# A change to a kernel

A Trainium2 kernel in raw Bass. Each change is traced through the code before it is run; then its result is given, and at the end why.

## The inputs

The reference program's inputs, by name, type and shape:

~~~text
L0_attn_x: float32 [8, 512, 512]
L0_attn_Wq: float32 [512, 2048]
L0_attn_Wk: float32 [512, 2048]
L0_attn_Wv: float32 [512, 2048]
L0_attn_Wg: float32 [512, 48]
L0_attn_Wo: float32 [2048, 512]
L0_ffn_W_r: float32 [512, 1]
L0_ffn_b_r: float32 [1]
L0_ffn_W1: float32 [512, 2048]
L0_ffn_b1: float32 [2048]
L0_ffn_W2: float32 [2048, 512]
L0_ffn_b2: float32 [512]
L0_ffn_position_ids: int32 [4, 1024]
L0_ffn_cache_position: int32 [1024]
~~~

## The kernel

This version passes the check below. Parts that the changes do not touch are left out, as marked.

~~~python
import numpy as np
import concourse.bass as bass
from concourse import mybir
from concourse.alu_op_type import AluOpType as ALU
B, N, D = 8, 512, 512
H, HD = 16, 128
BS = 64
NB = N // BS
WIN = 64
DFF = 4 * 512
KTOP = int(0.125 * 1024)
EPS = 1e-5
NEG = -1e30
P = 128
T = N // P
C = D // P
# ... lines 17 to 23 left out
PTOFF = [0, 512, 896, 1152]
PTQ0 = [0, 128, 256, 256]
PTW = 1408
def consts():
# ... lines 28 to 35 left out
    ident = np.eye(P)
    causal = np.where(p[None, :] <= p[:, None], 0.0, NEG)
# ... lines 38 to 43 left out
    before = np.where(p[:, None] < p[None, :], 1.0, 0.0)
    slot = np.broadcast_to(p[None, :], (P, P))
    ones = np.ones((P, P))
    misc = np.concatenate([x.reshape(P, -1) for x in (ident, causal, window, cmask, some)], 1)
    late = np.concatenate([before, slot, ones], 1)
    return rope.reshape(P, -1).astype(np.float32), misc.astype(np.float32), late.astype(np.float32)
MISC = {}
_at = 0
for _n, _w in (("ident", P), ("causal", P), ("window", P + WIN), ("cmask", T * NB), ("some", T)):
    MISC[_n] = (_at, _at + _w)
    _at += _w
MISCW = _at
class Region:
    def __init__(self, nc, at):
        self.nc, self.at = nc, at
    def __call__(self, name, shape, dt=F32):
        n = 4 if dt != BF16 else 2
        for s in shape[1:]:
            n *= s
        t = self.nc.alloc_sbuf_tensor_at(name, shape, dt, offset=self.at)
        self.at += -(-n // 32) * 32
        return t
def f32(ap):
    return ap.bitcast(F32)
def build(nc, x, wq, wk, wv, wg, wo, wr, br, w1, b1, w2, b2, rope_d, misc_d, late_d, out):
    keep = Region(nc, -(-nc.sbuf_base // 32) * 32)
    misc = keep("misc", [P, MISCW])
    ident_b = keep("ident_b", [P, P], BF16)
    causal_b = keep("causal_b", [P, P], BF16)
    rows_at = keep.at
    gates = keep("gates", [P, H * B, 3, T])
    xt_hi = keep("xt_hi", [P, B, C, N], F32R)
    xt_lo = keep("xt_lo", [P, B, C, N], F32R)
    phase = keep.at
    banks = [nc.alloc_psum_tensor(f"bank{i}", [P, 512], F32) for i in range(8)]
    o_dram = nc.dram_tensor("o_scratch", [H * B, P, N], F32, kind="Internal").ap()
    def m(name):
        a, b = MISC[name]
        return misc[:, a:b]
    normalise(nc, phase, banks, misc, m, ident_b, causal_b, gates, xt_hi, xt_lo, x, wg, misc_d)
    attend(nc, phase, banks, m, ident_b, causal_b, gates, xt_hi, xt_lo, wq, wk, wv, rope_d, o_dram)
    feed_forward(nc, rows_at, banks, m, o_dram, late_d, x, wo, wr, br, w1, b1, w2, b2, out)
def normalise(nc, phase, banks, misc, m, ident_b, causal_b, gates, xt_hi, xt_lo, x, wg, misc_d):
    r = Region(nc, phase)
    gates_v = gates[:].rearrange("p (h b) r t -> p h b r t", b=B)
    xin = r("xin", [P, 2, T, D])
    z = r("z", [P, T, D])
    stats = r("stats", [P, T, 6])
    mv = r("mv", [P, T, 2])
    ve = r("ve", [P, T])
    sd = r("sd", [P, T])
    y = r("y", [P, T])
    yy = r("yy", [P, T])
    ge = r("ge", [P, N])
    gs = r("gs", [P, T, 3 * H])
    wg_raw = r("wg_raw", [P, C, P])
    wg_hi = r("wg_hi", [P, C, P], F32R)
    wg_lo = r("wg_lo", [P, C, P], F32R)
    S = nc.alloc_semaphore
    misc_loaded, wg_zeroed, wg_loaded = S("misc_loaded"), S("wg_zeroed"), S("wg_loaded")
    x_loaded = [S("x_loaded0"), S("x_loaded1")]
    wg_split, masks_ready = S("wg_split"), S("masks_ready")
    stat_step, sd_ready, z_ready, xt_transposed = S("stat_step"), S("sd_ready"), S("z_ready"), S("xt_transposed")
# ... lines 107 to 170 stand in the diff
                                                gs[:, t:t + 1].rearrange("p o (r h) -> p o r h", r=3),
                                                1.0, None, ALU.mult).then_inc(g_step, 1)
                    dve.wait_ge(g_step, b * NG + T + 2)
# ... lines 174 to 213 stand in the diff
    w_raw = [r(f"w_raw{k}", [P, C, HD]) for k in range(3)]
    w_hi = [r(f"w_hi{k}", [P, C, HD], F32R) for k in range(3)]
    w_lo = [r(f"w_lo{k}", [P, C, HD], F32R) for k in range(3)]
    s_full = [r(f"s_full{k}", [P, N]) for k in range(2)]
    s_swap = [r(f"s_swap{k}", [P, N]) for k in range(2)]
    qk_hi = [r(f"qk_hi{k}", [P, N], F32R) for k in range(2)]
    qk_lo = [r(f"qk_lo{k}", [P, N], F32R) for k in range(2)]
    cosed = [r(f"cosed{k}", [P, N]) for k in range(2)]
    vt = r("vt", [P, N])
    v_hi = r("v_hi", [P, T, HD], F32R)
    v_lo = r("v_lo", [P, T, HD], F32R)
    e1 = r("e1", [P, E1W])
    e2 = r("e2", [P, T, P + WIN])
    pt_hi = r("pt_hi", [P, PTW], F32R)
    pt_lo = r("pt_lo", [P, PTW], F32R)
    o_sb = r("o_sb", [P, N])
    neg1 = r("neg1", [P, T])
    max2 = r("max2", [P, T])
    neg2 = r("neg2", [P, T])
    sc = r("sc", [P, T, NB])
    sc2 = r("sc2", [P, T, NB])
    mc = r("mc", [P, T])
    sums = r("sums", [P, 3, T])
    coef = r("coef", [P, 3, T])
    cb = r("cb", [P, T, NB])
    assert r.at <= nc.sbuf_usable_end, r.at
    S = nc.alloc_semaphore
    rope_loaded = S("rope_loaded")
    w_loaded = [S(f"w{k}_loaded") for k in range(3)]
    w_split = [S(f"w{k}_split") for k in range(3)]
    projected = [S(f"{k}_projected") for k in "qkv"]
    evacuated = [S(f"{k}_evacuated") for k in "qkv"]
    swapped = [S("q_swapped"), S("k_swapped")]
    cos_done = [S("q_cos"), S("k_cos")]
    sin_done = [S("q_sin"), S("k_sin")]
    roped = [S("q_roped"), S("k_roped")]
    hi_done = [S("q_hi_done"), S("k_hi_done")]
    lo_done = [S("q_lo_done"), S("k_lo_done")]
    v_transposed, v_hi_done, v_lo_done = S("v_transposed"), S("v_hi_done"), S("v_lo_done")
    scores_ready, negmax, window_masked, negmax2 = S("scores_ready"), S("negmax"), S("window_masked"), S("negmax2")
    cmp_step, exp_cmp, exp_full, exp_win = S("cmp_step"), S("exp_cmp"), S("exp_full"), S("exp_win")
    win_step = S("win_step")
    mixed, probs_ready = S("mixed"), S("probs_ready")
    pt_ready, pt_hi_done, pt_lo_done = S("pt_ready"), S("pt_hi_done"), S("pt_lo_done")
    out_ready, out_evacuated, out_slot_free, zeros_set = S("out_ready"), S("out_evacuated"), S("out_slot_free"), S("zeros_set")
    NC = T + 3 + 4
    w_dram = [w.rearrange("(c p) n -> p c n", p=P) for w in (wq, wk, wv)]
    QB = [4, 5, 5]
    def steps(eng, body, start=lambda h: None):
        start(0)
        body(0, 0, True, False, False, False)
        body(1, 1, True, True, False, False)
        with eng.Fori(2, B - 1) as b:
            body(b, b, True, True, True, False)
        with eng.Fori(1, H) as h:
            body(h * B - 1, B - 1, True, True, True, h)
            start(h)
            with eng.Fori(0, B - 1) as b:
                body(h * B + b, b, True, True, True, False)
        body(H * B - 1, B - 1, True, True, True, False)
        body(H * B, None, False, True, True, False)
        body(H * B + 1, None, False, False, True, False)
    with nc.Block() as block:
        @block.sync
        def _(sp):
            def load_weights(h):
                for k in range(3):
                    if not isinstance(h, int):
                        sp.wait_ge(w_split[k], h * 2)
                    sp.dma_start(w_raw[k][:], w_dram[k][:, :, bass.ds(h * HD, HD)]).then_inc(w_loaded[k], 16)
# ... lines 284 to 287 left out
            def body(u, b, project, score, end, split):
                if split is not False:
                    load_weights(split)
                if project:
                    swap(u, 0)
                    swap(u, 1)
                if end:
                    sp.wait_ge(out_evacuated, u)
                    sp.dma_start(o_dram[bass.ds(u - 2, 1)].rearrange("o p n -> p (o n)"), o_sb[:]).then_inc(out_slot_free, 16)
            load_weights(0)
            sp.dma_start(rope[:].rearrange("p a n -> p (a n)"), rope_d).then_inc(rope_loaded, 16)
            steps(sp, body)
            sp.wait_ge(out_slot_free, 16 + 16 * H * B)
        @block.gpsimd
        def _(pool):
            def turn_cos(u, k):
                pool.wait_ge(evacuated[k], u + 1)
                nc.gpsimd.tensor_tensor(cosed[k][:], s_full[k][:], rope[:, 0, :], ALU.mult).then_inc(cos_done[k], 1)
            def turn_sin(u, k):
                pool.wait_ge(swapped[k], u * 32 + 32)
                nc.gpsimd.tensor_tensor(s_swap[k][:], s_swap[k][:], rope[:, 1, :], ALU.mult).then_inc(sin_done[k], 1)
                pool.wait_ge(cos_done[k], u + 1)
                pool.wait_ge(sin_done[k], u + 1)
                nc.gpsimd.tensor_tensor(s_full[k][:], cosed[k][:], s_swap[k][:], ALU.add).then_inc(roped[k], 1)
            def low(u, k):
                pool.wait_ge(hi_done[k], u + 1)
                nc.gpsimd.tensor_tensor(qk_lo[k][:], s_full[k][:], f32(qk_hi[k][:]), ALU.subtract).then_inc(lo_done[k], 1)
            def body(u, b, project, score, end, split):
                if project:
                    for part in (turn_cos, turn_sin, low):
                        for k in range(2):
                            part(u, k)
# ... lines 320 to 322 left out
            steps(pool, body)
        @block.tensor
        def _(pe):
            head = [0]
            def project_one(u, b, k, h2):
                n = 0
                for c in range(C):
                    for w, v in ((w_hi, xt_hi), (w_hi, xt_lo), (w_lo, xt_hi)):
                        last = nc.tensor.matmul(banks[QB[k]][:, :], w[k][:, c, :], v[:, bass.ds(b, 1), c, :],
                                                start=(n == 0), stop=(n == 3 * C - 1))
                        n += 1
                last.then_inc(projected[k], 1)
            def body(u, b, project, score, end, split):
                first = isinstance(u, int) and u < 1
# ... lines 337 to 343 left out
                if score:
                    pe.wait_ge(lo_done[0], u)
                    pe.wait_ge(lo_done[1], u)
                    for t in range(T):
# ... lines 348 to 352 left out
                        nc.tensor.matmul(banks[t][:, t * P:(t + 1) * P], ident_b[:], causal_b[:], start=False, stop=True,
                                         skip_group_check=True).then_inc(scores_ready, 1)
                if end:
# ... lines 356 to 360 left out
                    for bank, js in ((6, (0,)), (7, (1,)), (4, (2, 3))):
                        at = 0
                        for j in js:
                            for t in range(j, T):
                                last = nc.tensor.transpose(banks[bank][:, at:at + P],
                                                           e1[:, E1OFF[t] + j * P:E1OFF[t] + (j + 1) * P], m("ident"))
                                at += P
                        last.then_inc(pt_ready, 1)
# ... lines 369 to 372 left out
                if score:
# ... lines 374 to 376 left out
                    for t in range(T):
                        last = nc.tensor.transpose(banks[7][:, t * P:(t + 1) * P], vt[:, t * P:(t + 1) * P], m("ident"))
                    last.then_inc(v_transposed, 1)
                if end:
                    n = 0
                    for j in range(T):
# ... lines 383 to 386 left out
                        for v, p in ((v_hi, pt_hi), (v_hi, pt_lo), (v_lo, pt_hi)):
                            last = nc.tensor.matmul(banks[6][:, PTQ0[j]:N], v[:, j, :], p[:, PTOFF[j]:PTOFF[j] + w],
                                                    start=(n == 0), stop=(n == 3 * T - 1), skip_group_check=True)
                            n += 1
                    last.then_inc(out_ready, 1)
# ... lines 392 to 394 left out
            steps(pe, body, start)
        @block.scalar
        def _(act):
            def evacuate(u, k):
                act.wait_ge(projected[k], u + 1)
                if k < 2 and not (isinstance(u, int) and u == 0):
                    act.wait_ge(lo_done[k], u)
                nc.scalar.activation((s_full[0], s_full[1], vt)[k][:], banks[QB[k]][:, :], ACT.Copy, scale=(HD ** -0.5 if k == 0 else 1.0))\
                    .then_inc(evacuated[k], 1)
            def split_weights(h, k):
                act.wait_ge(w_loaded[k], h * 16 + 16)
                if not isinstance(h, int):
                    act.wait_ge(projected[k], h * B)
                nc.scalar.activation(w_hi[k][:], w_raw[k][:], ACT.Copy).then_inc(w_split[k], 1)
            def high(u, k):
                act.wait_ge(roped[k], u + 1)
                nc.scalar.activation(qk_hi[k][:], s_full[k][:], ACT.Copy).then_inc(hi_done[k], 1)
            def body(u, b, project, score, end, split):
                for k in range(2):
                    if project:
                        evacuate(u, k)
                    if split is not False:
                        split_weights(split, k)
                if end:
                    for g in range(3):
                        w = (512, 384, 384)[g]
                        act.wait_ge(pt_ready, (u - 2) * 3 + g + 1)
                        if g < 2:
                            nc.scalar.activation(pt_hi[:, PTOFF[g]:PTOFF[g] + w], banks[6 + g][:, 0:w], ACT.Copy).then_inc(pt_hi_done, 1)
                        else:
                            nc.scalar.activation(pt_hi[:, PTOFF[2]:PTOFF[2] + 256], banks[4][:, 0:256], ACT.Copy)
                            nc.scalar.activation(pt_hi[:, PTW - P:PTW], banks[4][:, 256:384], ACT.Copy).then_inc(pt_hi_done, 1)
                if score:
                    for t in range(T):
                        w = (t + 1) * P
                        act.wait_ge(negmax, (u - 1) * T + t + 1)
                        nc.scalar.activation(e1[:, E1OFF[t]:E1OFF[t] + w], banks[t][:, 0:w], ACT.Exp, bias=neg1[:, t:t + 1],
                                             accum_out=sums[:, 1, t:t + 1]).then_inc(exp_full, 1)
                if project:
                    high(u, 0)
                    high(u, 1)
                    if score:
                        act.wait_ge(v_transposed, u)
                    evacuate(u, 2)
                if score:
                    act.wait_ge(negmax2, u)
                    for t in range(T):
                        lo = WIN if t == 0 else 0
                        nc.scalar.activation(e2[:, t, lo:], e2[:, t, lo:], ACT.Exp, bias=neg2[:, t:t + 1],
                                             accum_out=sums[:, 2, t:t + 1]).then_inc(exp_win, 1)
                        if t == 1:
                            act.wait_ge(cmp_step, (u - 1) * NC + T + 3)
                            nc.scalar.activation(sc[:], sc2[:], ACT.Exp).then_inc(exp_cmp, 1)
                if end:
                    act.wait_ge(out_ready, u - 1)
                    act.wait_ge(out_slot_free, (u - 2) * 16 + 16)
                    nc.scalar.activation(o_sb[:], banks[6][:, :], ACT.Copy).then_inc(out_evacuated, 1)
                if score:
                    act.wait_ge(v_transposed, u)
                    nc.scalar.activation(v_hi[:].rearrange("p t d -> p (t d)"), banks[7][:, :], ACT.Copy).then_inc(v_hi_done, 1)
                if split is not False:
                    split_weights(split, 2)
            for k in range(3):
                split_weights(0, k)
            steps(act, body)
        @block.vector
        def _(dve):
            def split_weights(h, k):
                dve.wait_ge(w_split[k], h * 2 + 1)
                nc.vector.tensor_tensor(w_lo[k][:], w_raw[k][:], f32(w_hi[k][:]), ALU.subtract).then_inc(w_split[k], 1)
            def mix(t):
                nb = 2 * (t + 1)
                e = e1[:, E1OFF[t]:E1OFF[t] + nb * BS].rearrange("p (n s) -> p n s", s=BS)
                nc.vector.scalar_tensor_tensor(out=e, in0=e, scalar=coef[:, 1, t:t + 1],
                                               in1=cb[:, t, 0:nb].rearrange("p (n o) -> p n o", o=1).to_broadcast([P, nb, BS]),
                                               op0=ALU.mult, op1=ALU.add).then_inc(mixed, 1)
            def mix_window(v, t):
# ... lines 472 to 474 left out
                nc.vector.scalar_tensor_tensor(out=e, in0=e2[:, t, lo:], scalar=coef[:, 2, t:t + 1], in1=e,
                                               op0=ALU.mult, op1=ALU.add).then_inc(probs_ready, 1)
            def body(u, b, project, score, end, split):
# ... lines 478 to 483 left out
                if end:
                    for g in range(3):
                        w = (512, 384, 384)[g]
                        dve.wait_ge(pt_hi_done, (u - 2) * 3 + g + 1)
                        if g < 2:
                            nc.vector.tensor_tensor(pt_lo[:, PTOFF[g]:PTOFF[g] + w], banks[6 + g][:, 0:w],
                                                    f32(pt_hi[:, PTOFF[g]:PTOFF[g] + w]), ALU.subtract).then_inc(pt_lo_done, 1)
                        else:
                            nc.vector.tensor_tensor(pt_lo[:, PTOFF[2]:PTOFF[2] + 256], banks[4][:, 0:256],
                                                    f32(pt_hi[:, PTOFF[2]:PTOFF[2] + 256]), ALU.subtract)
                            nc.vector.tensor_tensor(pt_lo[:, PTW - P:PTW], banks[4][:, 256:384],
                                                    f32(pt_hi[:, PTW - P:PTW]), ALU.subtract).then_inc(pt_lo_done, 1)
                if split is not False:
                    split_weights(split, 0)
                    split_weights(split, 1)
                if score:
                    for t in range(T):
# ... lines 501 to 506 left out
                        nc.vector.tensor_tensor_reduce(out=e2[:, t, lo:], in0=banks[t][:, k0:(t + 1) * P],
                                                       in1=m("window")[:, lo:], scale=1.0, scalar=-3e38, op0=ALU.add, op1=ALU.max,
                                                       accum_out=max2[:, t:t + 1]).then_inc(window_masked, 1)
                    dve.wait_ge(window_masked, v * T + T)
                    nc.vector.tensor_scalar(neg2[:], max2[:], -1.0, None, ALU.mult).then_inc(negmax2, 1)
                    dve.wait_ge(cmp_step, v * NC + T)
                    nc.vector.scalar_tensor_tensor(out=sc2[:], in0=sc[:], scalar=1.0 / BS,
                                                   in1=m("cmask").rearrange("p (t n) -> p t n", n=NB),
                                                   op0=ALU.mult, op1=ALU.add).then_inc(cmp_step, 1)
                    dve.wait_ge(cmp_step, v * NC + T + 1)
                    nc.vector.reduce_max(mc[:], sc2[:], AX.X).then_inc(cmp_step, 1)
                if score:
                    dve.wait_ge(cmp_step, v * NC + T + 2)
                    nc.vector.tensor_tensor(sc2[:], sc2[:], mc[:].rearrange("p (t o) -> p t o", o=1).to_broadcast([P, T, NB]),
                                            ALU.subtract).then_inc(cmp_step, 1)
# ... lines 522 to 524 left out
                    nc.vector.reciprocal(coef[:, 0:2], sums[:, 0:2]).then_inc(cmp_step, 1)
                    dve.wait_ge(cmp_step, v * NC + T + 5)
                    nc.vector.tensor_tensor(coef[:, 0:2], coef[:, 0:2], gates[:, bass.ds(v, 1), 0:2].rearrange("p o r t -> p (o r) t"),
                                            ALU.mult).then_inc(cmp_step, 1)
                    dve.wait_ge(cmp_step, v * NC + T + 6)
                    nc.vector.tensor_tensor(cb[:], sc[:], coef[:, 0, :].rearrange("p (t o) -> p t o", o=1).to_broadcast([P, T, NB]),
                                            ALU.mult).then_inc(cmp_step, 1)
                    dve.wait_ge(cmp_step, v * NC + T + 7)
                    for t in range(T):
                        mix(t)
                        if t == 0:
                            dve.wait_ge(v_hi_done, v + 1)
                            nc.vector.tensor_tensor(v_lo[:].rearrange("p t d -> p (t d)"), banks[7][:, :],
                                                            f32(v_hi[:].rearrange("p t d -> p (t d)")), ALU.subtract).then_inc(v_lo_done, 1)
                        if t == 1:
                            dve.wait_ge(exp_win, v * T + T)
                            nc.vector.reciprocal(coef[:, 2], sums[:, 2]).then_inc(win_step, 1)
                        if t == 2:
                            dve.wait_ge(win_step, v * 2 + 1)
                            nc.vector.tensor_tensor(coef[:, 2], coef[:, 2], gates[:, bass.ds(v, 1), 2].rearrange("p o t -> p (o t)"),
                                                    ALU.mult).then_inc(win_step, 1)
# ... lines 546 to 548 left out
                if split is not False:
                    split_weights(split, 2)
# ... lines 551 to 556 left out
            steps(dve, body)
def feed_forward(nc, misc_end, banks, m, o_dram, late_d, x, wo, wr, br, w1, b1, w2, b2, out):
    r = Region(nc, misc_end)
    zsel_hi = r("zsel_hi", [P, C, B * P], F32R)
    zsel_lo = r("zsel_lo", [P, C, B * P], F32R)
    place = r("place", [P, B, N], F32R)
    weight = r("weight", [P, B, T])
    base_dram = nc.dram_tensor("base_scratch", [B, P, T, D], F32, kind="Internal").ap()
    project_and_route(nc, r.at, banks, m, o_dram, late_d, x, wo, wr, br, zsel_hi, zsel_lo, place, weight, base_dram)
    experts(nc, r.at, banks, zsel_hi, zsel_lo, place, weight, base_dram, w1, b1, w2, b2, out)
def project_and_route(nc, at, banks, m, o_dram, late_d, x, wo, wr, br, zsel_hi, zsel_lo, place, weight, base_dram):
    r = Region(nc, at)
    G = 4
# ... lines 570 to 574 left out
    xin = r("xin2", [P, T, D])
# ... lines 576 to 579 left out
    before, slots, ones = (late[:, k * P:(k + 1) * P] for k in range(3))
# ... lines 581 to 584 left out
    stats, mv = r("stats2", [P, T, 6]), r("mv2", [P, T, 2])
    ve, sd, y, yy = (r(f"{k}_2", [P, T]) for k in ("ve", "sd", "y", "yy"))
    wraw, wcol, count, sel, unsel, selcum, slot_sb = (r(k, [P, T]) for k in ("wraw", "wcol", "count", "sel", "unsel", "selcum", "slot_sb"))
    assert r.at <= nc.sbuf_usable_end, r.at
    o_v = o_dram.rearrange("(h b) p n -> p h b n", b=B)
    wo_v = wo.rearrange("(k g p) d -> k p g d", p=P, g=G)
    S = nc.alloc_semaphore
# ... lines 592 to 594 left out
    x_loaded, acc_ready, x1_ready = S("x2_loaded"), S("acc_ready"), S("x1_ready")
    step, sd_ready, z2_ready = S("route_step"), S("sd2_ready"), S("z2_ready")
# ... lines 597 to 601 left out
    def batches(eng, body):
        with eng.Fori(0, B - 1) as b:
            body(b, True)
        body(B - 1, False)
    with nc.Block() as block:
        @block.sync
        def _(sp):
            def load_o(b, k):
                sp.wait_ge(lo_split, b * K + K + k - 1)
                sp.dma_start(o_raw[k % 2][:], o_v[:, k * G:(k + 1) * G, bass.ds(b, 1), :].rearrange("p g o n -> p (g o) n"))\
                    .then_inc(raw_loaded[k % 2], 16)
            def load_x(b):
                sp.wait_ge(x1_ready, b * T + 1)
                sp.dma_start(xin[:], x[bass.ds(b, 1)].rearrange("o (t p) d -> p (o t) d", p=P)).then_inc(x_loaded, 16)
            def body(b, more):
                if more:
                    for k in range(K):
                        load_o(b + 1, k)
                        if k == 1:
                            load_x(b + 1)
                sp.wait_ge(base_ready, b * T + T)
                sp.dma_start(base_dram[bass.ds(b, 1)].rearrange("o p t d -> p (o t) d"), x1[:]).then_inc(base_stored, 16)
# ... lines 624 to 633 left out
            batches(sp, body)
            sp.wait_ge(base_stored, 16 + 16 * B)
        @block.scalar
        def _(act):
            def high(b, k):
                act.wait_ge(raw_loaded[k % 2], b * 32 + (k // 2) * 16 + 48)
                act.wait_ge(chunk_used, b * K + k + 1)
                nc.scalar.activation(o_hi[k % 2][:], o_raw[k % 2][:], ACT.Copy).then_inc(hi_split, 1)
            def body(b, more):
                if more:
                    high(b + 1, 0)
                    high(b + 1, 1)
                act.wait_ge(step, b * NS + 9)
                nc.scalar.activation(sd[:], ve[:], ACT.Sqrt).then_inc(sd_ready, 1)
                if more:
                    high(b + 1, 2)
                    high(b + 1, 3)
                act.wait_ge(zsel_ready, b + 1)
                nc.scalar.activation(zsel_hi[:, :, bass.ds(b * P, P)], banks[6][:, :].rearrange("p (c s) -> p c s", c=C),
                                     ACT.Copy).then_inc(zsel_hi_done, 1)
                act.wait_ge(place_ready, b + 1)
                nc.scalar.activation(place[:, bass.ds(b, 1), :], banks[7][:, :], ACT.Copy).then_inc(place_done, 1)
            for k in range(K):
                act.wait_ge(raw_loaded[k % 2], k // 2 * 16 + 16)
                nc.scalar.activation(wo_hi[:, k * G:(k + 1) * G, :], o_raw[k % 2][:], ACT.Copy).then_inc(hi_split, 1)
            for k in range(K):
                high(0, k)
            batches(act, body)
        @block.gpsimd
        def _(pool):
            def low(b, k):
                pool.wait_ge(hi_split, b * K + K + k + 1)
                nc.gpsimd.tensor_tensor(o_lo[k % 2][:], o_raw[k % 2][:], f32(o_hi[k % 2][:]), ALU.subtract).then_inc(lo_split, 1)
            nc.gpsimd.memset(y[:], 0.0).then_inc(chunk_used, 1)
            nc.gpsimd.memset(yy[:], 0.0).then_inc(chunk_used, 1)
            nc.gpsimd.memset(sd[:], 0.0).then_inc(x1_ready, 1)
            nc.gpsimd.memset(ve[:], 0.0).then_inc(base_stored, 16)
            for k in range(K):
                pool.wait_ge(hi_split, k + 1)
                nc.gpsimd.tensor_tensor(wo_lo[:, k * G:(k + 1) * G, :], o_raw[k % 2][:], f32(wo_hi[:, k * G:(k + 1) * G, :]),
                                        ALU.subtract).then_inc(lo_split, 1)
            for k in range(K):
                low(0, k)
            with pool.Fori(0, B - 1) as b:
# ... lines 678 to 680 left out
        def _(pe):
            def chunk(b, k, first=False):
                pe.wait_ge(lo_split, b * K + K + k + 1)
                for t in range(T):
# ... lines 685 to 687 left out
                    for g in range(G):
                        for o, w in ((o_hi, wo_hi), (o_hi, wo_lo), (o_lo, wo_hi)):
                            last = nc.tensor.matmul(banks[t][:, :], o[k % 2][:, g, t * P:(t + 1) * P], w[:, k * G + g, :],
                                                    start=(k == 0 and n == 0), stop=(k == K - 1 and n == 3 * G - 1))
                            n += 1
                    if k == K - 1 and t < T - 1:
                        last.then_inc(acc_ready, 1)
                last.then_inc(chunk_used, 1)
            def body(b, more):
                if more:
                    chunk(b + 1, 0)
                pe.wait_ge(diag_ready, b * T + T)
                nc.tensor.matmul(banks[4][:, :], ones, diag[:], start=True, stop=True).then_inc(row_ready, 1)
                if more:
                    chunk(b + 1, 1)
                pe.wait_ge(sel_ready, b + 1)
                nc.tensor.matmul(banks[5][:, 0:T], before, sel[:], start=True, stop=False)
                nc.tensor.matmul(banks[5][:, 0:T], ones, selcum[:], start=False, stop=True).then_inc(slot_ready, 1)
                if more:
                    chunk(b + 1, 2)
                pe.wait_ge(onehot_ready, b * T + T)
                for c in range(C):
                    for t in range(T):
                        last = nc.tensor.matmul(banks[6][:, c * P:(c + 1) * P], z2[:, t, c * P:(c + 1) * P], onehot[:, t, :],
                                                start=(t == 0), stop=(t == T - 1))
                last.then_inc(zsel_ready, 1)
                for t in range(T):
                    last = nc.tensor.transpose(banks[7][:, t * P:(t + 1) * P], onehot[:, t, :], m("ident"))
                last.then_inc(place_ready, 1)
                if more:
                    chunk(b + 1, 3)
            for k in range(K):
                chunk(0, k, first=True)
            batches(pe, body)
        @block.vector
        def _(dve):
            v = nc.vector
            def body(b, more):
# ... lines 726 to 731 left out
                dve.wait_ge(x_loaded, b * 16 + 16)
                dve.wait_ge(base_stored, b * 16 + 16)
                for t in range(T):
# ... lines 735 to 738 left out
                    v.tensor_tensor(x1[:, t], xin[:, t], banks[t][:, :], ALU.add).then_inc(x1_ready, 1)
# ... lines 740 to 743 left out
                v.memset(yy[:], 0.0)
                for t in range(T):
                    did(v.bn_aggr(mv[:, t], stats[:, t]))
                after()
                did(v.tensor_scalar(ve[:], mv[:, :, 1], EPS, None, ALU.add))
                dve.wait_ge(sd_ready, b + 1)
                did(v.reciprocal(y[:], sd[:]))
                after()
                did(v.tensor_tensor(yy[:], y[:], y[:], ALU.mult))
                after()
                did(v.tensor_tensor(yy[:], yy[:], ve[:], ALU.mult))
                after()
                did(v.tensor_scalar(yy[:], yy[:], -0.5, 1.5, ALU.mult, ALU.add))
                after()
                did(v.tensor_tensor(y[:], yy[:], y[:], ALU.mult))
                after()
                for t in range(T):
                    v.tensor_scalar(z2[:, t], x1[:, t], mv[:, t, 0:1], y[:, t:t + 1], ALU.subtract, ALU.mult).then_inc(z2_ready, 1)
                dve.wait_ge(small_loaded, 48)
                for t in range(T):
                    dve.wait_ge(z2_ready, b * T + t + 1)
                    after()
                    did(v.tensor_tensor_reduce(out=junk[:], in0=z2[:, t], in1=wr_all[:], scale=1.0, scalar=0.0,
                                               op0=ALU.mult, op1=ALU.add, accum_out=wraw[:, t:t + 1]))
                after()
                did(v.tensor_scalar(wcol[:], wraw[:], br_all[:, 0:1], None, ALU.add))
                did(v.tensor_scalar(weight[:, bass.ds(b, 1), :], wraw[:].rearrange("p (o t) -> p o t", o=1), br_all[:, 0:1], None, ALU.add))
                after()
                for t in range(T):
                    v.tensor_scalar(diag[:, t * P:(t + 1) * P], m("ident"), wcol[:, t:t + 1], None, ALU.mult).then_inc(diag_ready, 1)
# ... lines 774 to 782 left out
                v.tensor_scalar(unsel[:], sel[:], -1.0, 1.0, ALU.mult, ALU.add).then_inc(step, 1)
# ... lines 784 to 787 left out
                v.tensor_tensor(selcum[:, 3:4], selcum[:, 2:3], sel[:, 2:3], ALU.add).then_inc(sel_ready, 1)
                for t in range(T):
                    v.scalar_tensor_tensor(out=x1[:, t], in0=z2[:, t], scalar=unsel[:, t:t + 1], in1=x1[:, t],
                                           op0=ALU.mult, op1=ALU.add).then_inc(base_ready, 1)
# ... lines 792 to 794 left out
                for t in range(T):
                    v.tensor_scalar(onehot[:, t], slots, slot_sb[:, t:t + 1], sel[:, t:t + 1],
                                    ALU.is_equal, ALU.mult).then_inc(onehot_ready, 1)
                dve.wait_ge(zsel_hi_done, b + 1)
                v.tensor_tensor(zsel_lo[:, :, bass.ds(b * P, P)], banks[6][:, :].rearrange("p (c s) -> p c s", c=C),
                                f32(zsel_hi[:, :, bass.ds(b * P, P)]), ALU.subtract).then_inc(zsel_lo_done, 1)
# ... lines 801 to 803 left out
def experts(nc, at, banks, zsel_hi, zsel_lo, place, weight, base_dram, w1, b1, w2, b2, out):
    r = Region(nc, at)
    GB = 4
    NG = B // GB
# ... lines 808 to 820 left out
    S = nc.alloc_semaphore
# ... lines 822 to 838 left out
    with nc.Block() as block:
        @block.sync
        def _(sp):
# ... lines 842 to 845 left out
            def load_ahead(pair, s, f):
                if not (isinstance(pair, int) and pair == 0):
                    sp.wait_ge(w1_lo_done, pair * 2 + s - 1)
                    sp.wait_ge(w2_lo_done, pair * 2 + s - 1)
                sp.dma_start(w1_raw[s][:].rearrange("p (c f) -> p c f", c=C), w1_v[:, :, bass.ds(f * P, P)]).then_inc(w_loaded[s], 16)
                sp.dma_start(w2_raw[s][:], w2_v[bass.ds(f, 1)].rearrange("o p d -> p (o d)")).then_inc(w_loaded[s], 16)
# ... lines 852 to 869 left out
            sp.wait_ge(stored, 16 * B)
        @block.gpsimd
        def _(pool):
            def low(pair, s, f, first, last):
                for raw, hi, lo, hi_done, lo_done in ((w1_raw, w1_hi, w1_lo, w1_hi_done, w1_lo_done),
                                                      (w2_raw, w2_hi, w2_lo, w2_hi_done, w2_lo_done)):
                    pool.wait_ge(hi_done, pair * 2 + s + 1)
                    nc.gpsimd.tensor_tensor(lo[s][:], raw[s][:], f32(hi[s][:]), ALU.subtract).then_inc(lo_done, 1)
# ... lines 878 to 880 left out
        def _(act):
            def high(which, pair, s):
                raw, hi, done = ((w1_raw, w1_hi, w1_hi_done), (w2_raw, w2_hi, w2_hi_done))[which]
                act.wait_ge(w_loaded[s], pair * 32 + 32)
                if not (isinstance(pair, int) and pair == 0):
                    act.wait_ge((hid_ready, step_done)[which], pair * 2 + s - 1)
                nc.scalar.activation(hi[s][:], raw[s][:], ACT.Copy).then_inc(done, 1)
            def body(pair, s, f, first, last):
                nxt = (pair + s, 1 - s)
                end = last and pair == B * P * FT // (GB * P) // 2 - 1
                if not end:
                    high(0, *nxt)
                act.wait_ge(hid_ready, pair * 2 + s + 1)
                nc.scalar.activation(hid[s][:], banks[4 + s][:, :], ACT.Gelu_apprx_tanh, bias=b1_sb[:, bass.ds(f, 1)]).then_inc(gelu_done, 1)
                act.wait_ge(gelu_done, pair * 2 + s + 1)
                nc.scalar.activation(hid_hi[s][:], hid[s][:], ACT.Copy).then_inc(hid_hi_done, 1)
                if not end:
                    high(1, *nxt)
# ... lines 899 to 901 left out
            for g in range(NG):
                tiles(act, g, body)
                for q in range(GB):
                    act.wait_ge(ff_ready, g * GB + q + 1)
                    nc.scalar.activation(ff_hi[:, q], ff[:, q], ACT.Copy).then_inc(ff_hi_done, 1)
        @block.tensor
        def _(pe):
            def hidden(g, pair, s):
                pe.wait_ge(w1_lo_done, pair * 2 + s + 1)
                k = 0
                for c in range(C):
                    for w, z in ((w1_hi, zsel_hi), (w1_hi, zsel_lo), (w1_lo, zsel_hi)):
                        last = nc.tensor.matmul(banks[4 + s][:, :], w[s][:, c * P:(c + 1) * P], z[:, c, g * GB * P:(g + 1) * GB * P],
                                                start=(k == 0), stop=(k == 3 * C - 1))
                        k += 1
                last.then_inc(hid_ready, 1)
            for g in range(NG):
                def body(pair, s, f, first, last):
                    if not last:
                        hidden(g, pair + s, 1 - s)
                    pe.wait_ge(w2_lo_done, pair * 2 + s + 1)
                    pe.wait_ge(hid_lo_done, pair * 2 + s + 1)
                    for q in range(GB):
                        for k, (h, w) in enumerate(((hid_hi, w2_hi), (hid_hi, w2_lo), (hid_lo, w2_hi))):
                            ins = nc.tensor.matmul(banks[q][:, :], h[s][:, q * P:(q + 1) * P], w[s][:],
                                                   start=(first and k == 0), stop=(last and k == 2))
                        if last and q < GB - 1:
                            ins.then_inc(ffacc_ready, 1)
                    ins.then_inc(step_done, 1)
# ... lines 931 to 935 left out
                for q in range(GB):
                    b = g * GB + q
                    pe.wait_ge(ff_lo_done, b + 1)
                    for t in range(T):
                        if q:
                            pe.wait_ge(final_ready, (b - 1) * T + t + 1)
                        for k, v in enumerate((ff_hi, ff_lo)):
                            last = nc.tensor.matmul(banks[4 + t][:, :], place[:, b, t * P:(t + 1) * P], v[:, q],
                                                    start=(k == 0), stop=(k == 1))
                        last.then_inc(spread_ready, 1)
        @block.vector
        def _(dve):
            def low(pair, s, f, first, last):
                dve.wait_ge(hid_hi_done, pair * 2 + s + 1)
                nc.vector.tensor_tensor(hid_lo[s][:], hid[s][:], f32(hid_hi[s][:]), ALU.subtract).then_inc(hid_lo_done, 1)
            dve.wait_ge(bias_loaded, 32)
            for g in range(NG):
                tiles(dve, g, low)
                for q in range(GB):
# ... lines 955 to 958 left out
                    nc.vector.tensor_tensor(ff[:, q], banks[q][:, :], b2_all[:], ALU.add).then_inc(ff_ready, 1)
                for q in range(GB):
                    dve.wait_ge(ff_hi_done, g * GB + q + 1)
                    nc.vector.tensor_tensor(ff_lo[:, q], ff[:, q], f32(ff_hi[:, q]), ALU.subtract).then_inc(ff_lo_done, 1)
                for q in range(GB):
                    b = g * GB + q
                    dve.wait_ge(base_loaded[b % 2], 16 * (b // 2 + 1))
                    for t in range(T):
                        dve.wait_ge(spread_ready, b * T + t + 1)
                        nc.vector.scalar_tensor_tensor(out=base[b % 2][:, t], in0=banks[4 + t][:, :], scalar=weight[:, b, t:t + 1],
                                                       in1=base[b % 2][:, t], op0=ALU.mult, op1=ALU.add).then_inc(final_ready, 1)
# ... lines 970 to 988 left out
~~~

## The check

Each version is built for the chip and then run in the instruction-level simulator with its race detector on. The run must end, and the outputs must be finite and agree with the reference within bounds. A version can fail by a data race, a semaphore race, a deadlock, NaN or inf, wrong values, a read of memory that it has not written, or a refusal by the build. The simulator fills memory that was never written with NaN and refuses most reads of bytes that still belong to an earlier tile.

## Change 1, to the kernel above

~~~diff
--- before.py
+++ after.py
@@ -107,64 +107,76 @@
     xt_hi_ready, xt_lo_ready, g_projected, g_exp = S("xt_hi_ready"), S("xt_lo_ready"), S("g_projected"), S("g_exp")
     g_transposed, g_step = S("g_transposed"), S("g_step")
     NSTAT, NG = 4 + 4 + 1 + 5, T + 3
+    def steps(eng, body):
+        body(0, 0, True, False, False)
+        body(1, 1, True, True, False)
+        with eng.Fori(1, B // 2) as pair:
+            for s in range(2):
+                body(pair * 2 + s, s, True, True, True)
+        body(B, 0, False, True, True)
+        body(B + 1, 1, False, False, True)
     with nc.Block() as block:
         @block.sync
         def _(sp):
-            sp.dma_start(misc[:], misc_d).then_inc(misc_loaded, 16)
             for b in range(B):
                 if b >= 2:
                     sp.wait_ge(z_ready, T * (b - 1))
                 sp.dma_start(xin[:, b % 2], x[b].rearrange("(t p) d -> p t d", p=P)).then_inc(x_loaded[b % 2], 16)
                 if b == 0:
+                    sp.dma_start(misc[:], misc_d).then_inc(misc_loaded, 16)
                     sp.wait_ge(wg_zeroed, 1)
                     sp.dma_start(wg_raw[:, :, 0:3 * H], wg.rearrange("(c p) n -> p c n", p=P)).then_inc(wg_loaded, 16)
         @block.gpsimd
         def _(pool):
             nc.gpsimd.memset(wg_raw[:], 0.0).then_inc(wg_zeroed, 1)
+            pool.wait_ge(misc_loaded, 16)
+            nc.gpsimd.tensor_copy(ident_b[:], m("ident")).then_inc(masks_ready, 1)
+            nc.gpsimd.tensor_copy(causal_b[:], m("causal")).then_inc(masks_ready, 1)
+            pool.wait_ge(wg_split, 1)
+            nc.gpsimd.tensor_tensor(wg_lo[:], wg_raw[:], f32(wg_hi[:]), ALU.subtract).then_inc(wg_split, 1)
         @block.vector
         def _(dve):
-            dve.wait_ge(misc_loaded, 16)
-            nc.vector.tensor_copy(ident_b[:], m("ident")).then_inc(masks_ready, 1)
-            nc.vector.tensor_copy(causal_b[:], m("causal")).then_inc(masks_ready, 1)
-            dve.wait_ge(wg_loaded, 16)
-            nc.vector.tensor_copy(wg_hi[:], wg_raw[:]).then_inc(wg_split, 1)
-            dve.wait_ge(wg_split, 1)
-            nc.vector.tensor_tensor(wg_lo[:], wg_raw[:], f32(wg_hi[:]), ALU.subtract).then_inc(wg_split, 1)
-            with dve.Fori(0, B // 2) as pair:
-                for s in range(2):
-                    b = pair * 2 + s
-                    dve.wait_ge(x_loaded[s], pair * 16 + 16)
+            def body(i, s, stat, split, gate):
+                if stat:
+                    dve.wait_ge(x_loaded[s], (i - s) * 8 + 16)
                     for t in range(T):
                         nc.vector.bn_stats(stats[:, t], xin[:, s, t]).then_inc(stat_step, 1)
-                    dve.wait_ge(stat_step, b * NSTAT + 4)
+                    dve.wait_ge(stat_step, i * NSTAT + 4)
                     nc.vector.memset(yy[:], 0.0)
                     for t in range(T):
                         nc.vector.bn_aggr(mv[:, t], stats[:, t]).then_inc(stat_step, 1)
-                    dve.wait_ge(stat_step, b * NSTAT + 8)
+                    dve.wait_ge(stat_step, i * NSTAT + 8)
                     nc.vector.tensor_scalar(ve[:], mv[:, :, 1], EPS, None, ALU.add).then_inc(stat_step, 1)
-                    dve.wait_ge(sd_ready, b + 1)
-                    nc.vector.reciprocal(y[:], sd[:]).then_inc(stat_step, 1)
-                    dve.wait_ge(stat_step, b * NSTAT + 10)
-                    nc.vector.tensor_tensor(yy[:], y[:], y[:], ALU.mult).then_inc(stat_step, 1)
-                    dve.wait_ge(stat_step, b * NSTAT + 11)
-                    nc.vector.tensor_tensor(yy[:], yy[:], ve[:], ALU.mult).then_inc(stat_step, 1)
-                    dve.wait_ge(stat_step, b * NSTAT + 12)
-                    nc.vector.tensor_scalar(yy[:], yy[:], -0.5, 1.5, ALU.mult, ALU.add).then_inc(stat_step, 1)
-                    dve.wait_ge(stat_step, b * NSTAT + 13)
-                    nc.vector.tensor_tensor(y[:], yy[:], y[:], ALU.mult).then_inc(stat_step, 1)
-                    dve.wait_ge(stat_step, b * NSTAT + 14)
-                    for t in range(T):
-                        nc.vector.tensor_scalar(z[:, t], xin[:, s, t], mv[:, t, 0:1], y[:, t:t + 1],
-                                                ALU.subtract, ALU.mult).then_inc(z_ready, 1)
+                if split:
                     for c in range(C):
-                        dve.wait_ge(xt_hi_ready, b * C + c + 1)
-                        nc.vector.tensor_tensor(xt_lo[:, bass.ds(b, 1), c, :], banks[c][:, :],
-                                                f32(xt_hi[:, bass.ds(b, 1), c, :]), ALU.subtract).then_inc(xt_lo_ready, 1)
+                        dve.wait_ge(xt_hi_ready, (i - 1) * C + c + 1)
+                        nc.vector.tensor_tensor(xt_lo[:, bass.ds(i - 1, 1), c, :], banks[c][:, :],
+                                                f32(xt_hi[:, bass.ds(i - 1, 1), c, :]), ALU.subtract).then_inc(xt_lo_ready, 1)
+                if gate:
+                    b = i - 2
                     dve.wait_ge(g_transposed, b + 1)
                     nc.vector.tensor_scalar(gs[:], banks[5][:, :].rearrange("p (t n) -> p t n", t=T)[:, :, 0:3 * H],
                                             1.0, None, ALU.add).then_inc(g_step, 1)
+                if stat:
+                    dve.wait_ge(sd_ready, i + 1)
+                    nc.vector.reciprocal(y[:], sd[:]).then_inc(stat_step, 1)
+                    dve.wait_ge(stat_step, i * NSTAT + 10)
+                    nc.vector.tensor_tensor(yy[:], y[:], y[:], ALU.mult).then_inc(stat_step, 1)
+                if gate:
                     dve.wait_ge(g_step, b * NG + 1)
                     nc.vector.reciprocal(gs[:], gs[:]).then_inc(g_step, 1)
+                if stat:
+                    dve.wait_ge(stat_step, i * NSTAT + 11)
+                    nc.vector.tensor_tensor(yy[:], yy[:], ve[:], ALU.mult).then_inc(stat_step, 1)
+                    dve.wait_ge(stat_step, i * NSTAT + 12)
+                    nc.vector.tensor_scalar(yy[:], yy[:], -0.5, 1.5, ALU.mult, ALU.add).then_inc(stat_step, 1)
+                    dve.wait_ge(stat_step, i * NSTAT + 13)
+                    nc.vector.tensor_tensor(y[:], yy[:], y[:], ALU.mult).then_inc(stat_step, 1)
+                    dve.wait_ge(stat_step, i * NSTAT + 14)
+                    for t in range(T):
+                        nc.vector.tensor_scalar(z[:, t], xin[:, s, t], mv[:, t, 0:1], y[:, t:t + 1],
+                                                ALU.subtract, ALU.mult).then_inc(z_ready, 1)
+                if gate:
                     dve.wait_ge(g_step, b * NG + 2)
                     for t in range(T):
                         nc.vector.tensor_scalar(gates_v[:, :, bass.ds(b, 1), :, t].rearrange("p h o r -> p o r h"),
@@ -174,40 +186,51 @@
                     gc = gates_v[:, :, bass.ds(b, 1), 0, :].rearrange("p h o t -> p o h t")
                     nc.vector.tensor_tensor(gc, gc, m("some").rearrange("p (o a t) -> p o a t", o=1, a=1).to_broadcast([P, 1, H, T]),
                                             ALU.mult).then_inc(g_step, 1)
+            dve.wait_ge(misc_loaded, 16)
+            steps(dve, body)
         @block.scalar
         def _(act):
-            with act.Fori(0, B // 2) as pair:
-                for s in range(2):
-                    b = pair * 2 + s
-                    act.wait_ge(stat_step, b * NSTAT + 9)
+            def body(i, s, stat, split, gate):
+                if stat:
+                    act.wait_ge(stat_step, i * NSTAT + 9)
                     nc.scalar.activation(sd[:], ve[:], ACT.Sqrt).then_inc(sd_ready, 1)
+                if isinstance(i, int) and i == 0:
+                    act.wait_ge(wg_loaded, 16)
+                    nc.scalar.activation(wg_hi[:], wg_raw[:], ACT.Copy).then_inc(wg_split, 1)
+                if stat:
                     for c in range(C):
-                        act.wait_ge(xt_transposed, b * C + c + 1)
-                        nc.scalar.activation(xt_hi[:, bass.ds(b, 1), c, :], banks[c][:, :], ACT.Copy).then_inc(xt_hi_ready, 1)
-                    act.wait_ge(g_projected, b + 1)
+                        act.wait_ge(xt_transposed, i * C + c + 1)
+                        nc.scalar.activation(xt_hi[:, bass.ds(i, 1), c, :], banks[c][:, :], ACT.Copy).then_inc(xt_hi_ready, 1)
+                if split:
+                    act.wait_ge(g_projected, i)
                     nc.scalar.activation(ge[:, :], banks[4][:, :], ACT.Exp, scale=-1.0).then_inc(g_exp, 1)
+            steps(act, body)
         @block.tensor
         def _(pe):
-            pe.wait_ge(misc_loaded, 16)
-            pe.wait_ge(wg_split, 2)
-            with pe.Fori(0, B // 2) as pair:
-                for s in range(2):
-                    b = pair * 2 + s
-                    pe.wait_ge(z_ready, b * T + T)
+            def body(i, s, stat, split, gate):
+                if gate:
+                    pe.wait_ge(g_exp, i - 1)
+                    if not stat:
+                        pe.wait_ge(g_step, (i - 3) * NG + 1)
+                    for t in range(T):
+                        last = nc.tensor.transpose(banks[5][:, t * P:(t + 1) * P], ge[:, t * P:(t + 1) * P], m("ident"))
+                    last.then_inc(g_transposed, 1)
+                if stat:
+                    pe.wait_ge(z_ready, i * T + T)
                     for c in range(C):
                         for t in range(T):
                             last = nc.tensor.transpose(banks[c][:, t * P:(t + 1) * P], z[:, t, c * P:(c + 1) * P], m("ident"))
                         last.then_inc(xt_transposed, 1)
-                    pe.wait_ge(xt_lo_ready, b * C + C)
+                if split:
+                    pe.wait_ge(xt_lo_ready, i * C)
                     for c in range(C):
                         for w, v in ((wg_hi, xt_hi), (wg_hi, xt_lo), (wg_lo, xt_hi)):
-                            last = nc.tensor.matmul(banks[4][:, :], w[:, c, :], v[:, bass.ds(b, 1), c, :],
+                            last = nc.tensor.matmul(banks[4][:, :], w[:, c, :], v[:, bass.ds(i - 1, 1), c, :],
                                                     start=(c == 0 and w is wg_hi and v is xt_hi), stop=(c == C - 1 and w is wg_lo))
                     last.then_inc(g_projected, 1)
-                    pe.wait_ge(g_exp, b + 1)
-                    for t in range(T):
-                        last = nc.tensor.transpose(banks[5][:, t * P:(t + 1) * P], ge[:, t * P:(t + 1) * P], m("ident"))
-                    last.then_inc(g_transposed, 1)
+            pe.wait_ge(misc_loaded, 16)
+            pe.wait_ge(wg_split, 2)
+            steps(pe, body)
 def attend(nc, phase, banks, m, ident_b, causal_b, gates, xt_hi, xt_lo, wq, wk, wv, rope_d, o_dram):
     r = Region(nc, phase)
     rope = r("rope", [P, 2, N])
~~~

### Trace

1. Hunks in order.
 - A `steps` driver runs bodies 0, 1, a loop over `pair` 1..3 (bodies 2..7), then 8 and 9. Flags are stat, split, gate.
 - SP: the `misc` load moves behind x[0].
 - Pool: takes `ident_b`, `causal_b` (`masks_ready`) and `wg_lo` (`wg_split`).
 - DVE: statistics of batch i, `xt_lo` of batch i-1 (banks 0-3), gates of batch i-2 (bank 5, `gs`, `g_step`).
 - ACT: `sd`, `wg_hi`, `xt_hi` of batch i, `ge` of batch i-1.
 - PE: `ge` transposes of batch i-2 (bank 5), z transposes of batch i (banks 0-3), projection of batch i-1 (bank 4).

2. Start-up. Pool's memset increments `wg_zeroed`; SP issues x[0] and `misc`, waits 1, then loads `wg_raw`. Pool then waits `misc_loaded` 16, which SP issued before its own wait, so there is no cycle. ACT waits `stat_step` 9 before it reaches `wg_hi`. DVE reaches 9 with only `misc_loaded` 16 and `x_loaded[0]` 16. ACT then waits `wg_loaded` 16 and raises `wg_split` to 1; Pool waits 1, subtracts and raises it to 2. PE waits for 2. Both increments of `wg_split` are ordered by Pool's wait. `wg_hi` and `wg_lo` are F32R outputs made by an ACT copy and a Pool subtract, forms that `attend` uses. Pool's operands are all SBUF, so its lack of PSUM access is not touched.

3. Mask copies: Pool reads `m("ident")` and `m("causal")` after `misc_loaded`, writing distinct bf16 tiles. Neither reads what the other wrote. The total of `masks_ready` remains 2.

4. `stat_step`, NSTAT = 14. Batch 0: bn_stats 4, aggr 8, `ve` 9, reciprocal 10, square 11, product 12, affine 13, `y` 14. Batch 1 begins at 14 and its first wait is 18; batch 7 ends at 112. Gate work increments `g_step` instead, so interleaving it leaves these numbers alone. `g_step`, NG = 7: `gs` 1, reciprocal 2, four gate writes 6, product 7; the remaining waits b*7+1, +2 and +6 match.

5. `x_loaded[s]` waits `(i - s) * 8 + 16`: i=0 and i=1 give 16, i=2 and 3 give 32, i=6 and 7 give 64. That is four loads per slot. SP refills slot b%2 after `z_ready` T*(b-1): for b=2 that is 4, all z of batch 0, the last reader of that slot. Only one load per semaphore is in flight.

6. Can the early statistics of batch i destroy `mv` or `y` while z of batch i-1 still reads them? The next bn_stats are issued after those z operations, and DVE waits `stat_step` i*14+4 before bn_aggr. DVE is strict FIFO by the Trainium skill's queue description on the TensorE page, so those completions follow the z operations. `stats` was released by the wait for 8 of the previous batch, `yy` by the wait for 14. ACT overwrites `sd` after 9 of batch i, issued behind the reciprocal of batch i-1, which was itself waited on. `ve` is rewritten after `sd_ready` of the previous batch. All closed.

7. `z` itself has one buffer. Can DVE body i write it while PE transposes batch i-1? Body i first executes split with `xt_hi_ready` up to (i-1)*4+4. ACT reached that only after `xt_transposed` i*4, all sixteen transposes of batch i-1. For i=1 that is 4 on both semaphores, for i=7 it is 28. Ordered.

8. Banks 0-3. PE body i overwrites them after `z_ready` i*4+4. The readers are ACT's `xt_hi` of batch i-1 and DVE's `xt_lo` of batch i-1. DVE waits `xt_hi_ready` before each `xt_lo`, so ACT and DVE do not meet in one bank, and the z operations are behind all four `xt_lo` in DVE's FIFO. The only doubt is that PE no longer waits `xt_lo_ready` of batch i-1 directly. A z completion marks the earlier DVE reads as finished, since the queue is FIFO and further `stat_step` waits on later instructions stand between them. Closed by `pe.wait_ge(z_ready, i * T + T)`.

9. Bank 4 and `ge`. PE body 1 writes bank 4 first. Body 2 waits `g_exp` 1 in its gate part before its own projection, body 7 waits 6, body 8 waits 7: each is the exp that read the preceding contents. ACT writes `ge` of batch i-1 after `g_projected` i. In PE body i the transposes of the old `ge` precede the projection, and the Trainium skill's TensorE page says matmuls complete in program order, so those reads are over. The projection reads batch i-1 after `xt_lo_ready` i*4, and ACT may write only batch i or a later one of `xt_hi` at that time.

10. Bank 5. PE body i writes batch i-2 over batch i-3, read by DVE in body i-1. With stat true there is no `g_step` wait. For i=3: the old read is the `gs` operation of batch 0 in DVE body 2. DVE waits `g_step` 1 before its z of batch 2, and PE body 2 already waited `z_ready` 12. So the read is complete. For i=7, PE had waited `z_ready` 28, behind `g_step` 29 of batch 4. For i=8 the printed wait is 5*7+1 = 36, for i=9 it is 43, matching batches 5 and 6. The drain, where no z exists, is thus covered.

11. `gs`: the next write follows the wait for b*7+6 of the previous batch, so the four readers are done. Its reciprocal waits b*7+1, its consumers b*7+2, with z work merely between.

12. Cycle check, middle body i=4. DVE: `xt_hi_ready` 16 from ACT body 3; `g_transposed` 3 from PE body 4's gate, which needs `g_exp` 3 from ACT body 3, which needs `g_projected` 3 from PE body 3, which needs `xt_lo_ready` 12 from DVE body 3. DVE then needs `sd_ready` 5, which ACT gives at the head of body 4 after `stat_step` 65, already issued. PE's z wait comes after its gate part, so it does not block `g_transposed`. Body 4 of PE then projects after `xt_lo_ready` 16, issued early in DVE body 4. No edge points forward.

13. Drain. Body 8: DVE splits batch 7 (`xt_hi_ready` 32) and gates batch 6 (`g_transposed` 7); PE projects batch 7 after `xt_lo_ready` 32; ACT exponentiates on `g_projected` 8. Body 9: PE waits `g_exp` 8 and transposes, DVE gates batch 7 on `g_transposed` 8. All eight batches receive `xt_hi`, `xt_lo` and gates. Indices `bass.ds(i - 1, 1)` run 0..7 and b runs 0..7. No buffer was added, so space is unchanged.

14. Weighing: no fault was found. The riskiest accesses are the overwrites of banks 0-3 and bank 5 without direct waits; both close through `pe.wait_ge(z_ready, i * T + T)` and DVE's order, with the extra `g_step` wait in the drain. The forecast is a pass.

Verdict before the run: it passes the check (chance of passing: 90 in 100).

### Result

The version passed the check.

## Why change 1 passed

A near version failed with a data race:

~~~text
PsumBankConflict: PSUM bank conflict (core 0): PE WRITE(bank5) and the earlier DVE READ(bank5) both use PSUM bank 5, partitions 0-31, and nothing orders them: the earlier instruction is DVE instruction #227 and engine PE is only synchronized with DVE instructions through #226.
Prior Instruction I-467 : DVE TensorScalarPtr wait:S[g_transposed]>=7 out=[dt.float32@gs_64_set:[[192, 128], [1, 192]]] in=[dt.float32@bank5_set:[[512, 128], [128, 4], [1, 48]], 1] op0=AluOpType.add reverse0=False op1=AluOpType.bypass reverse1=False apply_transpose=False is_tensor_scalar_addr=False is_scalar_tensor_tensor=False is_tensor_tensor_scan=False negate_second_output=False  update:S[g_step]++1
[cut]
~~~

From that version to this one:

~~~diff
--- before.py
+++ after.py
@@ -211,4 +211,6 @@
                 if gate:
                     pe.wait_ge(g_exp, i - 1)
+                    if not stat:
+                        pe.wait_ge(g_step, (i - 3) * NG + 1)
                     for t in range(T):
                         last = nc.tensor.transpose(banks[5][:, t * P:(t + 1) * P], ge[:, t * P:(t + 1) * P], m("ident"))
~~~

The weak place is bank 5 in the drain. PE rewrites it with `nc.tensor.transpose(banks[5]...)` after DVE has read the previous batch from it into `gs`. `pe.wait_ge(g_exp, i - 1)` tracks only ACT's exp, which reads bank 4 and writes `ge`.

While `stat` is true, no direct wait is needed. PE's `z_ready` wait in the previous body follows a z group that DVE issues after its bank 5 read and after `dve.wait_ge(g_step, b * NG + 1)`. Body 7's `z_ready` 32 likewise covers body 8.

Body 8 has no z, so nothing covers body 9. There `pe.wait_ge(g_step, (i - 3) * NG + 1)` gives 6*7+1 = 43, the increment of batch 6's `gs` read.

The near version lacks exactly this wait. Its message names that read: DVE #227 waits `S[g_transposed]>=7` and updates `g_step`, while PE is synchronized only through #226. That is likely the last `xt_lo` subtraction of batch 7, through `xt_lo_ready` 32.

The deciding rule is from the message: a PE write and a DVE read of one bank and quadrant must be ordered. The Trainium skill's PSUM page calls such an overlap a collision on the chip. In the old kernel, `pe.wait_ge(z_ready, b * T + T)` stood before every group of `ge` transposes and covered the preceding batch's read.

The trace in hindsight. The forecast was right. Step 10 decided it: it separated the bodies covered by `z_ready` from the drain and computed 36 for body 8 and 43 for body 9. A recount gives the same values. Only 43 is indispensable: in body 8 the read of batch 5 is already covered by body 7's `z_ready` 32, so 36 adds nothing.

Step 3 gives `masks_ready` a total of 2, and nothing in `normalise` waits on it. The pass agrees with the trace's account of `z`, banks 0-3 and bank 4. Behaviour on the chip was not run.

To carry over. When a loop is turned into a software pipeline and a buffer's reuse is ordered only through another stage's semaphore, check each drain body where that stage no longer runs. Find a wait there, or an earlier one on the same engine, that covers the last read of the buffer.
